# Three-stage software-pipelined perceiver block in raw Bass: latent cross-attention, single-head self-attention and a ternary/4-bit FFN over 16 batch pairs, with hand-written semaphores on all engines

A Trainium2 kernel in raw Bass, reviewed for correctness before it was run.

## The reference

~~~python
import numpy as np
import jax
import jax.numpy as jnp
def _softmax(x, axis=-1):
    return jax.nn.softmax(x, axis=axis)
def _gelu(x):
    return jax.nn.gelu(x, approximate=True)
def _silu(x):
    return jax.nn.silu(x)
def _sigmoid(x):
    return jax.nn.sigmoid(x)
def _layernorm(x, axis=-1, eps=1e-05):
    m = jnp.mean(x, axis=axis, keepdims=True)
    v = jnp.var(x, axis=axis, keepdims=True)
    return (x - m) / jnp.sqrt(v + eps)
def _scatter_add(tgt, idx, src, axis=0):
    return tgt.at[idx].add(src)
def _segment_sum(src, seg, n):
    return jax.ops.segment_sum(src, seg, n)
kernel_name = 'mk_perceiver_d1_seqx_r8_3b9205'
def setup_inputs(seed: int=0):
    np.random.seed(seed)
    _w = jnp.asarray
    def _rec_inputs():
        import jax
        import jax.numpy as jnp
        _rk = jax.random.key(seed)
        x = -0.0003929 + 0.9999 * jax.random.normal(jax.random.fold_in(_rk, 1), (32, 64, 512), jnp.float32)
        _lenS = 64 - jax.random.randint(jax.random.fold_in(_rk, 7), (32,), 0, max(1, 64 // 4) + 1, jnp.int32)
        _lenS2 = 128 - jax.random.randint(jax.random.fold_in(_rk, 8), (32,), 0, max(1, 128 // 4) + 1, jnp.int32)
        _ctx_4096P = jax.random.normal(jax.random.fold_in(_rk, 11), (32, 16, 512), jnp.float32)
        _ctx_4096c = jax.random.dirichlet(jax.random.fold_in(_rk, 511), 0.3 * jnp.ones((16,), jnp.float32), (32, 128))
        _ctx_4096t = jnp.einsum('bsk,bkd->bsd', _ctx_4096c, _ctx_4096P)
        _ctx_4096t = _ctx_4096t * jax.lax.rsqrt(jnp.mean(jnp.square(_ctx_4096t)) + 1e-12) * 0.953939
        ctx_4096 = 2.81802e-05 + 1.00001 * (_ctx_4096t + 0.3 * jax.random.normal(jax.random.fold_in(_rk, 611), (32, 128, 512), jnp.float32))
        return (x, ctx_4096)
    x, ctx_4096 = _rec_inputs()
    def _L0_xattn_setup():
        import jax, jax.numpy as jnp
        import numpy as np
        B, N, NKV = (2, 256, 256)
        E = 512
        H = 16
        HD = E // H
        LQ = E // 8
        LKV = E // 16
        key = jax.random.key(seed)
        ks = jax.random.split(key, 6)
        Q = jax.random.normal(ks[0], (B, N, E), dtype=jnp.float32)
        K = jax.random.normal(ks[1], (B, NKV, E), dtype=jnp.float32)
        Wq_d = jax.random.normal(ks[2], (E, LQ), dtype=jnp.float32) / np.sqrt(E)
        W_qk = jax.random.normal(ks[3], (LQ, H * LKV), dtype=jnp.float32) / np.sqrt(LQ)
        Wkv_d = jax.random.normal(ks[4], (E, LKV), dtype=jnp.float32) / np.sqrt(E)
        Wv_u = jax.random.normal(ks[5], (LKV, H * HD), dtype=jnp.float32) / np.sqrt(LKV)
        return {'Q': Q, 'K': K, 'Wq_d': Wq_d, 'W_qk': W_qk, 'Wkv_d': Wkv_d, 'Wv_u': Wv_u}
    _L0_xattn_all = _L0_xattn_setup()
    _L0_xattn_in = {k: v for k, v in _L0_xattn_all.items() if k in ('Wq_d', 'W_qk', 'Wkv_d', 'Wv_u')}
    del _L0_xattn_all
    def _L0_attn_setup():
        import jax, jax.numpy as jnp
        import numpy as np
        H = 512
        D = H // 4
        key = jax.random.key(seed)
        k1, k2, k3, k4, k5 = jax.random.split(key, 5)
        x = jax.random.normal(k1, (4, 512, H), dtype=jnp.float32)
        s_in = 1.0 / np.sqrt(H)
        Wqkv = jax.random.normal(k2, (H, 3 * D), dtype=jnp.float32) * s_in
        bqkv = jax.random.normal(k3, (3 * D,), dtype=jnp.float32) * 0.01
        Wo = jax.random.normal(k4, (D, H), dtype=jnp.float32) * (1.0 / np.sqrt(D))
        bo = jax.random.normal(k5, (H,), dtype=jnp.float32) * 0.01
        return {'x': x, 'Wqkv': Wqkv, 'bqkv': bqkv, 'Wo': Wo, 'bo': bo}
    _L0_attn_all = _L0_attn_setup()
    _L0_attn_in = {k: v for k, v in _L0_attn_all.items() if k in ('Wqkv', 'bqkv', 'Wo', 'bo')}
    del _L0_attn_all
    def _L0_ffn_setup():
        import jax, jax.numpy as jnp
        import numpy as np
        IN_FEATURES = 512
        OUT_FEATURES = 512
        BATCH, SEQ = (4, 512)
        def hadamard_matrix(size: int) -> np.ndarray:
            h = np.ones((1, 1), dtype=np.float32)
            block = np.array([[1.0, 1.0], [1.0, -1.0]], dtype=np.float32) / np.sqrt(2.0, dtype=np.float32)
            while h.shape[0] < size:
                h = np.kron(block, h).astype(np.float32)
            return h
        def quantize_activations_4bit(x):
            scale = jnp.clip(jax.lax.stop_gradient(jnp.max(jnp.abs(x), axis=-1, keepdims=True)), 1e-05, None) / 7.0
            q = jnp.clip(jnp.round(x / scale), -8.0, 7.0) * scale
            return x + jax.lax.stop_gradient(q - x)
        def ternary_quantize_ste(w):
            scale = jnp.clip(jax.lax.stop_gradient(jnp.mean(jnp.abs(w), axis=1, keepdims=True)), 1e-05, None)
            n = w / scale
            ternary = jnp.where(n > 0.5, 1.0, jnp.where(n < -0.5, -1.0, 0.0))
            q = ternary * scale
            return w + jax.lax.stop_gradient(q - w)
        key = jax.random.key(seed)
        kx, kw = jax.random.split(key)
        x = jax.random.normal(kx, (BATCH, SEQ, IN_FEATURES), dtype=jnp.float32)
        bound = 1.0 / np.sqrt(IN_FEATURES)
        weight = jax.random.uniform(kw, (OUT_FEATURES, IN_FEATURES), minval=-bound, maxval=bound, dtype=jnp.float32)
        hadamard = jnp.asarray(hadamard_matrix(IN_FEATURES))
        return {'x': x, 'weight': weight, 'hadamard': hadamard}
    _L0_ffn_all = _L0_ffn_setup()
    _L0_ffn_in = {k: v for k, v in _L0_ffn_all.items() if k in ('weight', 'hadamard')}
    del _L0_ffn_all
    return {'x': x, 'ctx_4096': ctx_4096, 'L0_xattn_Wq_d': _L0_xattn_in['Wq_d'], 'L0_xattn_W_qk': _L0_xattn_in['W_qk'], 'L0_xattn_Wkv_d': _L0_xattn_in['Wkv_d'], 'L0_xattn_Wv_u': _L0_xattn_in['Wv_u'], 'L0_attn_Wqkv': _L0_attn_in['Wqkv'], 'L0_attn_bqkv': _L0_attn_in['bqkv'], 'L0_attn_Wo': _L0_attn_in['Wo'], 'L0_attn_bo': _L0_attn_in['bo'], 'L0_ffn_weight': _L0_ffn_in['weight'], 'L0_ffn_hadamard': _L0_ffn_in['hadamard']}
def reference(x, ctx_4096, L0_xattn_Wq_d, L0_xattn_W_qk, L0_xattn_Wkv_d, L0_xattn_Wv_u, L0_attn_Wqkv, L0_attn_bqkv, L0_attn_Wo, L0_attn_bo, L0_ffn_weight, L0_ffn_hadamard):
    import jax
    import jax.numpy as jnp
    def _L0_xattn_ref(Q, K, Wq_d, W_qk, Wkv_d, Wv_u):
        import jax, jax.numpy as jnp
        import numpy as np
        B, N, NKV = (2, 256, 256)
        E = 512
        H = 16
        HD = E // H
        LQ = E // 8
        LKV = E // 16
        b, n, _ = Q.shape
        nkv = K.shape[1]
        C_q = Q @ Wq_d
        C_kv = K @ Wkv_d
        CqWqk = (C_q @ W_qk).reshape(b, n, H, LKV)
        scores = jnp.einsum('bnhl,bkl->bhnk', CqWqk, C_kv) / jnp.sqrt(jnp.asarray(LKV, dtype=Q.dtype))
        attn = jax.nn.softmax(scores, axis=-1)
        V_up = (C_kv @ Wv_u).reshape(b, nkv, H, HD)
        out = jnp.einsum('bhnk,bkhd->bnhd', attn, V_up)
        return out.reshape(b, n, H * HD)
    def _L0_attn_ref(x, Wqkv, bqkv, Wo, bo):
        import jax, jax.numpy as jnp
        import numpy as np
        H = 512
        D = H // 4
        B, S, C = x.shape
        d = C // 4
        qkv = jnp.einsum('bsc,cf->bsf', x, Wqkv) + bqkv
        qkv = qkv.reshape(B, S, 3, d)
        q, k, v = (qkv[:, :, 0], qkv[:, :, 1], qkv[:, :, 2])
        scale = 1.0 / jnp.sqrt(jnp.float32(d)).astype(x.dtype)
        attn = jnp.einsum('bqd,bkd->bqk', q, k) * scale
        attn = jax.nn.softmax(attn, axis=-1)
        out = jnp.einsum('bqk,bkd->bqd', attn, v)
        return jnp.einsum('bqd,dc->bqc', out, Wo) + bo
    def _L0_ffn_ref(x, weight, hadamard):
        import jax, jax.numpy as jnp
        import numpy as np
        IN_FEATURES = 512
        OUT_FEATURES = 512
        BATCH, SEQ = (4, 512)
        def hadamard_matrix(size: int) -> np.ndarray:
            h = np.ones((1, 1), dtype=np.float32)
            block = np.array([[1.0, 1.0], [1.0, -1.0]], dtype=np.float32) / np.sqrt(2.0, dtype=np.float32)
            while h.shape[0] < size:
                h = np.kron(block, h).astype(np.float32)
            return h
        def quantize_activations_4bit(x):
            scale = jnp.clip(jax.lax.stop_gradient(jnp.max(jnp.abs(x), axis=-1, keepdims=True)), 1e-05, None) / 7.0
            q = jnp.clip(jnp.round(x / scale), -8.0, 7.0) * scale
            return x + jax.lax.stop_gradient(q - x)
        def ternary_quantize_ste(w):
            scale = jnp.clip(jax.lax.stop_gradient(jnp.mean(jnp.abs(w), axis=1, keepdims=True)), 1e-05, None)
            n = w / scale
            ternary = jnp.where(n > 0.5, 1.0, jnp.where(n < -0.5, -1.0, 0.0))
            q = ternary * scale
            return w + jax.lax.stop_gradient(q - w)
        xh = x @ hadamard
        xq = quantize_activations_4bit(xh)
        wq = ternary_quantize_ste(weight)
        return jnp.einsum('bsd,od->bso', xq, wq)
    x = x + _L0_xattn_ref(_layernorm(x, axis=-1), ctx_4096, L0_xattn_Wq_d, L0_xattn_W_qk, L0_xattn_Wkv_d, L0_xattn_Wv_u)
    x = x + _L0_attn_ref(_layernorm(x, axis=-1), L0_attn_Wqkv, L0_attn_bqkv, L0_attn_Wo, L0_attn_bo)
    x = x + _L0_ffn_ref(_layernorm(x, axis=-1), L0_ffn_weight, L0_ffn_hadamard)
    return x
_drawn_inputs = setup_inputs
def setup_inputs(seed=0):
    import zlib
    import numpy as np
    out = dict(_drawn_inputs(seed))
    spreads = {}
    factors = {'L0_attn_bqkv': 3.173, 'L0_attn_bo': 3.387}
    for name, (base, spread) in spreads.items():
        noise = np.random.default_rng([zlib.crc32(name.encode()), seed]).standard_normal(out[name].shape)
        drawn = base * np.exp(spread * noise) if base else spread * noise
        out[name] = jnp.asarray(drawn.astype(out[name].dtype))
    for name, factor in factors.items():
        out[name] = (out[name] * factor).astype(out[name].dtype)
    return out
~~~

## The kernel

A first version; none has passed the check yet.

The kernel runs the whole layer on one core, two batches (128 tokens) per step, with three pairs in flight: stage A does cross-attention, Bp self-attention and C the quantised FFN. The first LayerNorm is folded away by centring `Wq_d` and putting the reciprocal deviation into the exp scale. The cross-attention softmax denominator comes from a ones column in `ckv_n`, and the value bias is folded into `const_row`. PSUM is split into four score banks and four work banks, and every hand-over is ordered by monotone counters whose wait values follow the loop variable.

~~~python
from contextlib import ExitStack
import numpy as np
import concourse.bass as bass
from concourse import mybir
F32 = mybir.dt.float32
BF16 = mybir.dt.bfloat16
ALU = mybir.AluOpType
ACT = mybir.ActivationFunctionType
AX = mybir.AxisListType
P = 128
B, SQ, SKV, E = 32, 64, 128, 512
PAIRS = B // 2
EC = E // P
NH, LAT = 16, 32
LQ = E // 8
D2 = E // 4
EPS = 1e-5
ROUND = 1.5 * 2.0 ** 23
QMAX, QMIN, FLOOR = 7.0, -8.0, 1e-5
def perceiver_kernel(nc, x_rows, x_cols, ctx_cols, wq_d, w_qk, wkv_d, wv_u, wqkv, bqkv, wo, bo, weight, hadamard, out):
    with ExitStack() as ctx:
        def sb(name, shape, dt=F32):
            return ctx.enter_context(nc.sbuf_tensor(name, shape, dt))
        def sem(name):
            return ctx.enter_context(nc.semaphore(name))
        wq_raw = sb("wq_raw", [P, EC, LQ])
        wq_c = sb("wq_c", [P, EC, LQ])
        wkv4 = sb("wkv4", [P, EC, 4, LAT])
        wqk2 = sb("wqk2", [P, E])
        wv_bd = sb("wv_bd", [P, EC, P])
        wqkv_s = sb("wqkv_s", [P, EC, 3 * D2])
        b_qkv = sb("b_qkv", [P, 3])
        wo_s = sb("wo_s", [P, E])
        bo_row = sb("bo_row", [P, E])
        bv_wide = sb("bv_wide", [P, P])
        const_row = sb("const_row", [P, E])
        had_s = sb("had_s", [P, EC, E])
        w_rows = sb("w_rows", [P, EC, E])
        w_neg = sb("w_neg", [P, E])
        tern = sb("tern", [P, EC, E], BF16)
        tern_t = sb("tern_t", [P, EC, E], BF16)
        w_abs = sb("w_abs", [P, EC])
        w_scale = sb("w_scale", [P, EC])
        w_half = sb("w_half", [P, EC])
        w_nhalf = sb("w_nhalf", [P, EC])
        w_wide = sb("w_wide", [P, EC, P])
        scale_row = sb("scale_row", [P, E])
        ident = sb("ident", [P, P])
        ident_b = sb("ident_b", [P, P], BF16)
        mean_w = sb("mean_w", [P, P])
        power = sb("power", [P, 1])
        xt = sb("xt", [P, 2, EC, P])
        ct = sb("ct", [P, 2, EC, 2 * SKV])
        xr = sb("xr", [P, 2, E])
        stat1 = sb("stat1", [P, 6])
        mv1 = sb("mv1", [P, 2])
        var1 = sb("var1", [P, 1])
        rstd1 = sb("rstd1", [P, 1])
        rstd1_d = sb("rstd1_d", [P, 2])
        cq = sb("cq", [P, P])
        ckv_t = sb("ckv_t", [P, 2, SKV])
        q_t = sb("q_t", [P, 2, EC, SQ])
        ckv_n = sb("ckv_n", [P, 2, LAT + 1])
        mx = sb("mx", [P, 2, 8])
        prob = sb("prob", [P, 2, 8, SKV])
        prob_t = sb("prob_t", [P, 2, 8, P])
        rsum = sb("rsum", [P, 2, 8, 1])
        u_n = sb("u_n", [P, NH * LAT])
        u_t = sb("u_t", [P, EC, P])
        x2 = sb("x2", [P, E])
        stat2 = sb("stat2", [P, 6])
        mv2 = sb("mv2", [P, 2])
        aux2 = sb("aux2", [P, 2])
        rstd2 = sb("rstd2", [P, 1])
        x2n = sb("x2n", [P, E])
        x2b = sb("x2b", [P, E])
        x2t = sb("x2t", [P, EC, P])
        q2 = sb("q2", [P, P])
        k2 = sb("k2", [P, P])
        v2 = sb("v2", [P, P])
        mx2 = sb("mx2", [P, 1])
        s2s = sb("s2s", [P, SQ])
        p2 = sb("p2", [P, P])
        sum2 = sb("sum2", [P, 1])
        rsum2 = sb("rsum2", [P, 1])
        p2t = sb("p2t", [P, P])
        o2t = sb("o2t", [P, P])
        x3 = sb("x3", [P, 2, E])
        stat3 = sb("stat3", [P, 6])
        mv3 = sb("mv3", [P, 2])
        aux3 = sb("aux3", [P, 2])
        rstd3 = sb("rstd3", [P, 1])
        x3n = sb("x3n", [P, E])
        x3t = sb("x3t", [P, EC, P])
        amax = sb("amax", [P, 1])
        qscale = sb("qscale", [P, 1])
        qinv = sb("qinv", [P, 1])
        z = sb("z", [P, E])
        qi = sb("qi", [P, E], BF16)
        qi_t = sb("qi_t", [P, EC, P], BF16)
        prod = sb("prod", [P, E])
        res = sb("res", [P, 2, E])
        ps = ctx.enter_context(nc.psum_tensor("ps", [P, 8, 512], F32))
        W0, W1, W2, W3 = 4, 5, 6, 7
        bank0b = ps[:, W0, :].bitcast(BF16)
        ld_w = {k: sem("ld_" + k) for k in ("wq", "wkv", "wqk", "wv", "wqkv", "b", "wo", "w", "had")}
        ld_xt = [sem(f"ld_xt{i}") for i in range(2)]
        ld_ct = [sem(f"ld_ct{i}") for i in range(2)]
        ld_xr = [sem(f"ld_xr{i}") for i in range(2)]
        stored = [sem(f"stored{i}") for i in range(2)]
        (consts_set, ident_set, zero_wv, mean_made, wq_ready, wabs_done, wscale_done, whalf_done, neg_done,
         tern_done, ternt_made, ternt_read, wide_done, row_made, row_read, cb_made, const_ready, bvw_done) = [sem(n) for n in (
            "consts_set", "ident_set", "zero_wv", "mean_made", "wq_ready", "wabs_done", "wscale_done", "whalf_done",
            "neg_done", "tern_done", "ternt_made", "ternt_read", "wide_done", "row_made", "row_read", "cb_made",
            "const_ready", "bvw_done")]
        names = ("cq", "ckvt", "qt", "ckvn", "s", "u", "ut", "xo", "x2t", "qkv", "s2", "p2t", "o2t", "wo", "x3t",
                 "had", "qit", "int")
        made = {k: sem("made_" + k) for k in names}
        read = {k: sem("read_" + k) for k in names}
        pt_made, pt_read = sem("pt_made"), [sem("pt_read_act"), sem("pt_read_dve")]
        done = {k: sem("done_" + k) for k in (
            "stat1", "mv1", "var1", "rstd1", "rstd1d", "mx", "exp", "rsum", "stat2", "mv2", "aux2", "rstd2", "x2n",
            "x2b", "mx2", "s2s", "exp2", "rsum2", "stat3", "mv3", "aux3", "rstd3", "x3n", "amax", "qscale", "qinv", "z",
            "qi", "res")}
        def after(eng, s, pair, per=1):
            if isinstance(pair, int) and pair < 0:
                return
            eng.wait_ge(s, (pair + 1) * per)
        def settled_count(eng, pair):
            return pair + 1 if isinstance(pair, int) else eng.snap(pair + 1)
        def pipeline(body):
            body(0, 0, 0, True, False, False)
            body(1, 0, 1, True, True, False)
            def steps(eng):
                with eng.Fori(1, PAIRS // 2) as j:
                    body(j * 2, j, 0, True, True, True)
                    body(j * 2 + 1, j, 1, True, True, True)
            return steps, lambda: (body(PAIRS, PAIRS // 2, 0, False, True, True),
                                   body(PAIRS + 1, PAIRS // 2, 1, False, False, True))
        def pt_copy(eng, copy, a, g):
            eng.wait_ge(pt_made, a * 4 + g + 1)
            after(eng, made["u"], a - 1)
            return copy(prob_t[:, g // 2, 4 * (g % 2):4 * (g % 2) + 4, :],
                        ps[:, g, :].rearrange("p (i t) -> p i t", i=4))
        block = ctx.enter_context(nc.Block())
        @block.sync
        def _(sp):
            def load(pair, k, par):
                after(sp, made["cq"], pair - 2)
                sp.dma_start(xt[:, par], x_cols[bass.ds(pair, 1)].rearrange("o p c t -> (o p) c t")).then_inc(ld_xt[par], 16)
                after(sp, made["ckvt"], pair - 2)
                sp.dma_start(ct[:, par], ctx_cols[bass.ds(pair, 1)].rearrange("o p c t -> (o p) c t")).then_inc(ld_ct[par], 16)
                after(sp, read["xo"], pair - 2)
                sp.dma_start(xr[:, par], x_rows[bass.ds(pair, 1)].rearrange("o p e -> (o p) e")).then_inc(ld_xr[par], 16)
            def store(pair, par):
                after(sp, done["res"], pair)
                sp.dma_start(out[bass.ds(pair, 1)].rearrange("o p e -> (o p) e"), res[:, par]).then_inc(stored[par], 16)
            sp.dma_start(wq_raw[:], wq_d.rearrange("(c p) n -> p c n", p=P)).then_inc(ld_w["wq"], 16)
            load(0, 0, 0)
            for r in range(4):
                sp.dma_start(wkv4[:, :, r, :], wkv_d.rearrange("(c p) n -> p c n", p=P)).then_inc(ld_w["wkv"], 16)
            for r in range(2):
                sp.dma_start(wqk2[64 * r:64 * r + 64, :], w_qk).then_inc(ld_w["wqk"], 16)
            sp.wait_ge(zero_wv, 1)
            for r in range(4):
                sp.dma_start(wv_bd[32 * r:32 * r + 32, :, 32 * r:32 * r + 32],
                             wv_u.rearrange("l (c r d) -> l c r d", c=EC, r=4)[:, :, r, :]).then_inc(ld_w["wv"], 16)
            load(1, 0, 1)
            sp.dma_start(w_rows[:], weight.rearrange("(c p) n -> p c n", p=P)).then_inc(ld_w["w"], 16)
            for s in range(3):
                sp.dma_start(b_qkv[:, s:s + 1], bqkv.rearrange("(s p o) -> s p o", p=P, o=1)[s]).then_inc(ld_w["b"], 16)
            sp.dma_start(bo_row[:], bo.rearrange("(o n) -> o n", o=1).to_broadcast([P, E])).then_inc(ld_w["b"], 16)
            sp.dma_start(wo_s[:], wo).then_inc(ld_w["wo"], 16)
            sp.dma_start(wqkv_s[:], wqkv.rearrange("(c p) n -> p c n", p=P)).then_inc(ld_w["wqkv"], 16)
            sp.dma_start(had_s[:], hadamard.rearrange("(c p) n -> p c n", p=P)).then_inc(ld_w["had"], 16)
            with sp.Fori(0, PAIRS // 2 - 1) as j:
                load(j * 2 + 2, j + 1, 0)
                store(j * 2, 0)
                load(j * 2 + 3, j + 1, 1)
                store(j * 2 + 1, 1)
            store(PAIRS - 2, 0)
            store(PAIRS - 1, 1)
            sp.wait_ge(stored[0], 16 * PAIRS // 2)
            sp.wait_ge(stored[1], 16 * PAIRS // 2)
        @block.gpsimd
        def _(pool):
            nc.gpsimd.memset(mean_w[:], 1.0 / E).then_inc(consts_set, 1)
            nc.gpsimd.memset(power[:], -0.5).then_inc(consts_set, 1)
            nc.gpsimd.memset(ckv_n[:], 1.0).then_inc(consts_set, 1)
            nc.gpsimd.memset(wv_bd[:], 0.0).then_inc(zero_wv, 1)
            nc.gpsimd.memset(ident[:], 0.0).then_inc(ident_set, 1)
            nc.gpsimd.memset(ident_b[:], 0.0).then_inc(ident_set, 1)
            nc.gpsimd.memset(p2[:], 0.0).then_inc(consts_set, 1)
            pool.wait_ge(ident_set, 2)
            for m in (ident, ident_b):
                nc.gpsimd.affine_select(out=m[:], in_=m[:], compare_op=ALU.not_equal, fill=1.0, base=0,
                                        pattern=[[-1, P]], channel_multiplier=1).then_inc(ident_set, 1)
            pool.wait_ge(consts_set, 4)
            def body(n, k, par, A, Bp, C):
                a, b, c = n, n - 1, n - 2
                if A:
                    after(pool, done["var1"], a)
                    after(pool, done["rstd1d"], a - 1)
                    nc.gpsimd.tensor_tensor(rstd1[:], var1[:], power[:], ALU.pow).then_inc(done["rstd1"], 1)
                    exps, rstds = settled_count(pool, 2 * a - 1), settled_count(pool, a)
                    pool.wait_ge(consts_set, 4)
                    if not isinstance(a, int) or a > 0:
                        pool.wait_ge(done["exp"], exps)
                    pool.wait_ge(done["rstd1"], rstds)
                    for bb in range(2):
                        for half in range(2):
                            last = nc.gpsimd.tensor_copy(rstd1_d[64 * half:64 * half + 64, bb:bb + 1],
                                                         rstd1[64 * bb:64 * bb + 64, :])
                    last.then_inc(done["rstd1d"], 1)
                if Bp:
                    after(pool, done["aux3"], b)
                    nc.gpsimd.tensor_tensor(rstd3[:], aux3[:, 0:1], power[:], ALU.pow).then_inc(done["rstd3"], 1)
                    after(pool, made["x3t"], b - 1)
                    rstds = settled_count(pool, b)
                    pool.wait_ge(consts_set, 4)
                    pool.wait_ge(done["rstd3"], rstds)
                    nc.gpsimd.tensor_scalar(x3n[:], x3[:, 1 - par], aux3[:, 1:2], rstd3[:], ALU.add, ALU.mult)\
                        .then_inc(done["x3n"], 1)
                if C:
                    after(pool, read["int"], c)
                    if not isinstance(k, int) or k > 1:
                        pool.wait_ge(stored[par], (k - 1) * 16)
                    nc.gpsimd.tensor_tensor(res[:, par], prod[:], x3[:, par], ALU.add).then_inc(done["res"], 1)
                if A:
                    after(pool, done["aux2"], a)
                    nc.gpsimd.tensor_tensor(rstd2[:], aux2[:, 0:1], power[:], ALU.pow).then_inc(done["rstd2"], 1)
                    after(pool, made["x2t"], a - 1)
                    rstds = settled_count(pool, a)
                    pool.wait_ge(consts_set, 4)
                    pool.wait_ge(done["rstd2"], rstds)
                    nc.gpsimd.tensor_scalar(x2n[:], x2[:], aux2[:, 1:2], rstd2[:], ALU.add, ALU.mult)\
                        .then_inc(done["x2n"], 1)
                    if isinstance(a, int) and a == 0:
                        pool.wait_ge(const_ready, 1)
                    after(pool, read["wo"], a - 1)
                    nc.gpsimd.tensor_tensor(x2b[:], x2[:], const_row[:], ALU.add).then_inc(done["x2b"], 1)
            steps, tail = pipeline(body)
            steps(pool)
            tail()
        @block.scalar
        def _(act):
            def copy(dst, src):
                return nc.scalar.activation(dst, src, ACT.Copy)
            def body(n, k, par, A, Bp, C):
                a, b, c = n, n - 1, n - 2
                if A:
                    after(act, made["cq"], a)
                    after(act, made["qt"], a - 1)
                    copy(cq[:], ps[:, W0, 0:P]).then_inc(read["cq"], 1)
                    after(act, made["ckvt"], a)
                    after(act, made["s"], a - 1)
                    copy(ckv_t[:], ps[:, W1, 0:2 * SKV].rearrange("p (b k) -> p b k", b=2)).then_inc(read["ckvt"], 1)
                if Bp:
                    after(act, made["x2t"], b)
                    after(act, made["qkv"], b - 1)
                    copy(x2t[:], ps[:, W2, :].rearrange("p (c t) -> p c t", c=EC)).then_inc(read["x2t"], 1)
                if C:
                    after(act, made["x3t"], c)
                    after(act, made["had"], c - 1)
                    copy(x3t[:], ps[:, W3, :].rearrange("p (c t) -> p c t", c=EC)).then_inc(read["x3t"], 1)
                if Bp:
                    after(act, made["qkv"], b)
                    if isinstance(b, int) and b == 0:
                        act.wait_ge(ld_w["b"], 64)
                    after(act, made["s2"], b - 1)
                    after(act, made["o2t"], b - 1)
                    nc.scalar.activation(q2[:], ps[:, W0, 0:P], ACT.Identity, bias=b_qkv[:, 0:1])
                    nc.scalar.activation(k2[:], ps[:, W0, P:2 * P], ACT.Identity, bias=b_qkv[:, 1:2])
                    copy(v2[:], ps[:, W0, 2 * P:3 * P]).then_inc(read["qkv"], 1)
                if A:
                    after(act, made["qt"], a)
                    after(act, made["s"], a - 1)
                    copy(q_t[:], ps[:, W1, :].rearrange("p (c b q) -> p b c q", c=EC, b=2)).then_inc(read["qt"], 1)
                    after(act, made["ckvn"], a)
                    after(act, made["u"], a - 1)
                    copy(ckv_n[:, :, 0:LAT], ps[:, W2, 0:2 * LAT].rearrange("p (b l) -> p b l", b=2))\
                        .then_inc(read["ckvn"], 1)
                if Bp:
                    after(act, done["s2s"], b)
                    after(act, made["p2t"], b - 1)
                    after(act, done["rsum2"], b - 1)
                    for bb in range(2):
                        h = slice(64 * bb, 64 * bb + 64)
                        last = nc.scalar.activation(p2[h, h], s2s[h, :], ACT.Exp, scale=float(D2) ** -0.5,
                                                    accum_out=sum2[h, :])
                        last.then_inc(done["exp2"], 1)
                    after(act, made["p2t"], b)
                    after(act, made["o2t"], b - 1)
                    copy(p2t[:], ps[:, W0, 0:P]).then_inc(read["p2t"], 1)
                if A:
                    after(act, done["rstd1d"], a)
                    exp_b(act, a, 0)
                if Bp:
                    after(act, made["o2t"], b)
                    after(act, made["wo"], b - 1)
                    copy(o2t[:], ps[:, W2, 0:P]).then_inc(read["o2t"], 1)
                if A:
                    exp_b(act, a, 1)
                    for g in range(3):
                        pt_copy(act, copy, a, g).then_inc(pt_read[0], 1)
                    after(act, made["ut"], a)
                    after(act, made["xo"], a - 1)
                    copy(u_t[:], ps[:, W0, :].rearrange("p (c t) -> p c t", c=EC)).then_inc(read["ut"], 1)
            def exp_b(act, a, bb):
                if isinstance(a, int):
                    act.wait_ge(read["s"], 2 * a + 1 + bb)
                else:
                    act.wait_ge(read["s"], a * 2 + 1 + bb)
                nc.scalar.activation(prob[:, bb], prob[:, bb], ACT.Exp, scale=rstd1_d[:, bb:bb + 1])\
                    .then_inc(done["exp"], 1)
            steps, tail = pipeline(body)
            steps(act)
            tail()
        @block.vector
        def _(dve):
            V = nc.vector
            dve.wait_ge(mean_made, 1)
            V.tensor_tensor(wq_c[:], wq_raw[:], ps[:, W0, 0:LQ].unsqueeze(1).to_broadcast([P, EC, LQ]),
                            ALU.subtract).then_inc(wq_ready, 1)
            dve.wait_ge(ld_w["w"], 16)
            V.tensor_reduce(w_abs[:], w_rows[:], AX.X, ALU.add, apply_absolute_value=True).then_inc(wabs_done, 1)
            dve.wait_ge(wabs_done, 1)
            V.tensor_scalar(w_scale[:], w_abs[:], 1.0 / E, FLOOR, ALU.mult, ALU.max).then_inc(wscale_done, 1)
            dve.wait_ge(wscale_done, 1)
            V.tensor_scalar(w_half[:], w_scale[:], 0.5, None, ALU.mult)
            V.tensor_scalar(w_nhalf[:], w_scale[:], -0.5, None, ALU.mult).then_inc(whalf_done, 1)
            V.tensor_copy(w_wide[:], w_scale[:].unsqueeze(2).to_broadcast([P, EC, P])).then_inc(wide_done, 1)
            dve.wait_ge(whalf_done, 1)
            for c in range(EC):
                V.tensor_scalar(w_neg[:], w_rows[:, c, :], w_nhalf[:, c:c + 1], None, ALU.is_lt).then_inc(neg_done, 1)
                dve.wait_ge(neg_done, c + 1)
                V.scalar_tensor_tensor(tern[:, c, :], w_rows[:, c, :], w_half[:, c:c + 1], w_neg[:], ALU.is_gt,
                                       ALU.subtract).then_inc(tern_done, 1)
            dve.wait_ge(ld_w["b"], 64)
            V.tensor_copy(bv_wide[:], b_qkv[:, 2:3].to_broadcast([P, P])).then_inc(bvw_done, 1)
            for c in range(EC):
                dve.wait_ge(ternt_made, c + 1)
                V.tensor_copy(tern_t[:, c, :], bank0b[:, 0:E] if c % 2 == 0 else ps[:, W1, :].bitcast(BF16)[:, 0:E])\
                    .then_inc(ternt_read, 1)
            dve.wait_ge(row_made, 1)
            V.tensor_copy(scale_row[:], ps[:, W2, :]).then_inc(row_read, 1)
            dve.wait_ge(cb_made, 1)
            V.tensor_tensor(const_row[:], ps[:, W3, :], bo_row[:], ALU.add).then_inc(const_ready, 1)
            def stats(src, stat, mv, aux, key, pair):
                V.bn_stats(stat[:], src).then_inc(done["stat" + key], 1)
                stat_count = settled_count(dve, pair)
                dve.wait_ge(ld_w["w"], 16)
                dve.wait_ge(done["stat" + key], stat_count)
                V.bn_aggr(mv[:], stat[:]).then_inc(done["mv" + key], 1)
                after(dve, done["mv" + key], pair)
                after(dve, done["x" + key + "n"], pair - 1)
                V.tensor_scalar(aux[:, 1:2], mv[:, 0:1], -1.0, None, ALU.mult)
                V.tensor_scalar(aux[:, 0:1], mv[:, 1:2], EPS, None, ALU.add).then_inc(done["aux" + key], 1)
            def body(n, k, par, A, Bp, C):
                a, b, c = n, n - 1, n - 2
                if A:
                    dve.wait_ge(ld_xr[par], (k + 1) * 16)
                    V.bn_stats(stat1[:], xr[:, par]).then_inc(done["stat1"], 1)
                    stat_count = settled_count(dve, a)
                    dve.wait_ge(ld_w["w"], 16)
                    dve.wait_ge(done["stat1"], stat_count)
                    V.bn_aggr(mv1[:], stat1[:]).then_inc(done["mv1"], 1)
                    after(dve, done["mv1"], a)
                    after(dve, done["rstd1"], a - 1)
                    V.tensor_scalar(var1[:], mv1[:, 1:2], EPS, float(LAT), ALU.add, ALU.mult).then_inc(done["var1"], 1)
                if Bp:
                    after(dve, made["s2"], b)
                    V.tensor_reduce(mx2[:], ps[:, W3, 0:SQ], AX.X, ALU.max).then_inc(done["mx2"], 1)
                    after(dve, done["mx2"], b)
                    after(dve, done["exp2"], b - 1, 2)
                    V.tensor_scalar(s2s[:], ps[:, W3, 0:SQ], mx2[:], None, ALU.subtract).then_inc(done["s2s"], 1)
                    after(dve, done["exp2"], b, 2)
                    V.reciprocal(rsum2[:], sum2[:]).then_inc(done["rsum2"], 1)
                if A:
                    after(dve, made["s"], a)
                    for bb in range(2):
                        s_b = ps[:, 0:4, 256 * bb:256 * bb + 256].rearrange("p r (h k) -> p r h k", h=2)
                        V.tensor_reduce(mx[:, bb].rearrange("p (r h) -> p r h", r=4), s_b, AX.X, ALU.max)\
                            .then_inc(done["mx"], 1)
                        dve.wait_ge(done["mx"], a * 2 + 1 + bb)
                        if bb == 0:
                            after(dve, pt_made, a - 1, 4)
                        V.tensor_tensor(prob[:, bb].rearrange("p (r h) k -> p r h k", r=4), s_b,
                                        mx[:, bb].rearrange("p (r h o) -> p r h o", r=4, o=1)
                                        .to_broadcast([P, 4, 2, SKV]), ALU.subtract).then_inc(read["s"], 1)
                if C:
                    after(dve, made["had"], c)
                    V.tensor_reduce(amax[:], ps[:, W1, :], AX.X, ALU.max, apply_absolute_value=True)\
                        .then_inc(done["amax"], 1)
                    after(dve, done["amax"], c)
                    V.tensor_scalar(qscale[:], amax[:], FLOOR, 1.0 / QMAX, ALU.max, ALU.mult)\
                        .then_inc(done["qscale"], 1)
                    after(dve, done["qscale"], c)
                    V.reciprocal(qinv[:], qscale[:]).then_inc(done["qinv"], 1)
                    after(dve, done["qinv"], c)
                    V.tensor_scalar(z[:], ps[:, W1, :], qinv[:], ROUND, ALU.mult, ALU.add).then_inc(read["had"], 1)
                    after(dve, read["had"], c)
                    after(dve, made["qit"], c - 1)
                    V.tensor_scalar(qi[:], z[:], ROUND, QMAX, ALU.subtract, ALU.min).then_inc(done["qi"], 1)
                if Bp:
                    after(dve, made["wo"], b)
                    after(dve, done["x2b"], b)
                    after(dve, done["res"], b - 2)
                    V.scalar_tensor_tensor(x3[:, 1 - par], ps[:, W3, :], rsum2[:], x2b[:], ALU.mult, ALU.add)\
                        .then_inc(read["wo"], 1)
                    after(dve, read["wo"], b)
                if C:
                    after(dve, made["qit"], c)
                    after(dve, made["int"], c - 1)
                    V.tensor_scalar(qi_t[:], bank0b[:, 0:E].rearrange("p (c t) -> p c t", c=EC), QMIN, None, ALU.max)\
                        .then_inc(read["qit"], 1)
                if Bp:
                    stats(x3[:, 1 - par], stat3, mv3, aux3, "3", b)
                if A:
                    pt_copy(dve, V.tensor_copy, a, 3).then_inc(pt_read[1], 1)
                if C:
                    after(dve, made["int"], c)
                    after(dve, done["res"], c - 1)
                    V.scalar_tensor_tensor(prod[:], ps[:, W2, :], qscale[:], scale_row[:], ALU.mult, ALU.mult)\
                        .then_inc(read["int"], 1)
                if A:
                    u = ps[:, W1:W3 + 1:2, 0:8 * (LAT + 1)].rearrange("p b (h l) -> p b h l", h=8)
                    after(dve, made["u"], a)
                    V.reciprocal(rsum[:], u[:, :, :, LAT:LAT + 1]).then_inc(done["rsum"], 1)
                    after(dve, done["rsum"], a)
                    after(dve, made["ut"], a - 1)
                    V.tensor_tensor(u_n[:].rearrange("p (b h l) -> p b h l", b=2, h=8), u[:, :, :, 0:LAT],
                                    rsum[:].to_broadcast([P, 2, 8, LAT]), ALU.mult).then_inc(read["u"], 1)
                    after(dve, made["xo"], a)
                    after(dve, done["x2b"], a - 1)
                    V.tensor_tensor(x2[:], ps[:, W2, :], xr[:, par], ALU.add).then_inc(read["xo"], 1)
                    after(dve, read["xo"], a)
                    stats(x2[:], stat2, mv2, aux2, "2", a)
            steps, tail = pipeline(body)
            steps(dve)
            tail()
        @block.tensor
        def _(pe):
            pe.wait_ge(consts_set, 4)
            pe.wait_ge(ld_w["wq"], 16)
            for c in range(EC):
                mm = pe.matmul(ps[:, W0, 0:LQ], mean_w[:], wq_raw[:, c, :], start=(c == 0), stop=(c == EC - 1))
            mm.then_inc(mean_made, 1)
            pe.wait_ge(ident_set, 4)
            pe.wait_ge(wq_ready, 1)
            for c in range(EC):
                pe.wait_ge(tern_done, EC)
                if c >= 2:
                    pe.wait_ge(ternt_read, c - 1)
                bank = bank0b if c % 2 == 0 else ps[:, W1, :].bitcast(BF16)
                for o in range(EC):
                    mm = pe.transpose(bank[:, o * P:(o + 1) * P], tern[:, o, c * P:(c + 1) * P], ident_b[:])
                mm.then_inc(ternt_made, 1)
            pe.wait_ge(wide_done, 1)
            for o in range(EC):
                mm = pe.matmul(ps[:, W2, o * P:(o + 1) * P], w_wide[:, o, :], ident[:], start=True, stop=True)
            mm.then_inc(row_made, 1)
            pe.wait_ge(bvw_done, 1)
            pe.wait_ge(ld_w["wo"], 16)
            pe.matmul(ps[:, W3, :], bv_wide[:], wo_s[:], start=True, stop=True).then_inc(cb_made, 1)
            pe.wait_ge(ternt_read, EC)
            pe.wait_ge(row_read, 1)
            pe.wait_ge(const_ready, 1)
            for key, count in (("wkv", 4), ("wqk", 2), ("wv", 4)):
                pe.wait_ge(ld_w[key], 16 * count)
            def body(n, k, par, A, Bp, C):
                a, b, c = n, n - 1, n - 2
                if A:
                    pe.wait_ge(ld_xt[par], (k + 1) * 16)
                    after(pe, read["ut"], a - 1)
                    for i in range(2):
                        for t in range(2):
                            ch = 2 * t + i
                            mm = pe.matmul(ps[64 * t:64 * t + 64, W0, 0:P], wq_c[:, ch, :], xt[:, par, ch, :],
                                           start=(i == 0), stop=(i == 1))
                    mm.then_inc(made["cq"], 1)
                    pe.wait_ge(ld_ct[par], (k + 1) * 16)
                    after(pe, read["u"], a - 1)
                    for ch in range(EC):
                        mm = pe.matmul(ps[:, W1, 0:2 * SKV], wkv4[:, ch].rearrange("p r l -> p (r l)"),
                                       ct[:, par, ch, :], start=(ch == 0), stop=(ch == EC - 1))
                    mm.then_inc(made["ckvt"], 1)
                if Bp:
                    after(pe, done["x2n"], b)
                    after(pe, read["xo"], b)
                    for ch in range(EC):
                        mm = pe.transpose(ps[:, W2, ch * P:(ch + 1) * P], x2n[:, ch * P:(ch + 1) * P], ident[:])
                    mm.then_inc(made["x2t"], 1)
                if C:
                    after(pe, done["x3n"], c)
                    after(pe, read["u"], a - 1 if A else PAIRS - 1)
                    after(pe, read["wo"], c)
                    for ch in range(EC):
                        mm = pe.transpose(ps[:, W3, ch * P:(ch + 1) * P], x3n[:, ch * P:(ch + 1) * P], ident[:])
                    mm.then_inc(made["x3t"], 1)
                if Bp:
                    after(pe, read["x2t"], b)
                    if A:
                        after(pe, read["cq"], a)
                    else:
                        after(pe, read["ut"], PAIRS - 1)
                    if isinstance(b, int) and b == 0:
                        pe.wait_ge(ld_w["wqkv"], 16)
                    for s in range(2):
                        for ch in range(EC):
                            pe.matmul(ps[:, W0, s * P:(s + 1) * P], wqkv_s[:, ch, s * P:(s + 1) * P], x2t[:, ch, :],
                                      start=(ch == 0), stop=(ch == EC - 1))
                    for ch in range(EC):
                        mm = pe.matmul(ps[:, W0, 2 * P:3 * P], x2t[:, ch, :], wqkv_s[:, ch, 2 * P:3 * P],
                                       start=(ch == 0), stop=(ch == EC - 1))
                    mm.then_inc(made["qkv"], 1)
                if A:
                    after(pe, read["cq"], a)
                    after(pe, read["ckvt"], a)
                    for ch in range(EC):
                        mm = pe.matmul(ps[:, W1, ch * P:(ch + 1) * P], wqk2[:, ch * P:(ch + 1) * P], cq[:],
                                       start=True, stop=True)
                    mm.then_inc(made["qt"], 1)
                    x2ts = settled_count(pe, b) if Bp else 0
                    pe.wait_ge(ident_set, 4)
                    if Bp:
                        pe.wait_ge(read["x2t"], x2ts)
                    for bb in range(2):
                        mm = pe.transpose(ps[:, W2, bb * LAT:(bb + 1) * LAT], ckv_t[0:LAT, bb, :], ident[0:LAT, 0:LAT])
                    mm.then_inc(made["ckvn"], 1)
                if Bp:
                    after(pe, read["qkv"], b)
                    if C:
                        after(pe, read["x3t"], c)
                    for bb in range(2):
                        h = slice(64 * bb, 64 * bb + 64)
                        mm = pe.matmul(ps[h, W3, 0:SQ], q2[:, h], k2[:, h], start=True, stop=True)
                    mm.then_inc(made["s2"], 1)
                if A:
                    after(pe, read["qt"], a)
                    after(pe, pt_read[0], a - 1, 3)
                    after(pe, pt_read[1], a - 1)
                    for bb in range(2):
                        for h in range(2):
                            for r in range(4):
                                g = slice(32 * r, 32 * r + 32)
                                mm = pe.matmul(ps[:, r, 256 * bb + P * h:256 * bb + P * h + P],
                                               q_t[g, bb, 2 * h:2 * h + 2, :].rearrange("p c q -> p (c q)"),
                                               ckv_t[g, bb, :], start=True, stop=True)
                    mm.then_inc(made["s"], 1)
                if Bp:
                    after(pe, done["exp2"], b, 2)
                    pe.transpose(ps[:, W0, 0:P], p2[:], ident[:]).then_inc(made["p2t"], 1)
                if C:
                    after(pe, read["x3t"], c)
                    if A:
                        after(pe, read["qt"], a)
                    if isinstance(c, int) and c == 0:
                        pass
                    pe.wait_ge(ld_w["had"], 16)
                    for ch in range(EC):
                        mm = pe.matmul(ps[:, W1, :], x3t[:, ch, :], had_s[:, ch, :], start=(ch == 0),
                                       stop=(ch == EC - 1))
                    mm.then_inc(made["had"], 1)
                if Bp:
                    after(pe, read["p2t"], b)
                    if A:
                        after(pe, read["ckvn"], a)
                    pe.matmul(ps[:, W2, 0:P], v2[:], p2t[:], start=True, stop=True).then_inc(made["o2t"], 1)
                    after(pe, read["o2t"], b)
                    after(pe, done["s2s"], b)
                    pe.matmul(ps[:, W3, :], o2t[:], wo_s[:], start=True, stop=True).then_inc(made["wo"], 1)
                if A:
                    after(pe, read["s"], a, 2)
                    for g in range(4):
                        if g % 2 == 0:
                            pe.wait_ge(done["exp"], a * 2 + g // 2 + 1)
                        for i in range(4):
                            mm = pe.transpose(ps[:, g, i * P:(i + 1) * P], prob[:, g // 2, 4 * (g % 2) + i, :], ident[:])
                        mm.then_inc(pt_made, 1)
                if C:
                    after(pe, done["qi"], c)
                    if Bp:
                        after(pe, read["p2t"], b)
                    for ch in range(EC):
                        mm = pe.transpose(bank0b[:, ch * P:(ch + 1) * P], qi[:, ch * P:(ch + 1) * P], ident_b[:])
                    mm.then_inc(made["qit"], 1)
                    after(pe, read["qit"], c)
                    if Bp:
                        after(pe, read["o2t"], b)
                    for ch in range(EC):
                        mm = pe.matmul(ps[:, W2, :], qi_t[:, ch, :], tern_t[:, ch, :], start=(ch == 0),
                                       stop=(ch == EC - 1))
                    mm.then_inc(made["int"], 1)
                if A:
                    after(pe, pt_read[0], a, 3)
                    after(pe, pt_read[1], a)
                    after(pe, read["ckvn"], a)
                    if C:
                        after(pe, read["had"], c)
                    if Bp:
                        after(pe, read["wo"], b)
                    for head in range(NH):
                        ch, r = head // 4, head % 4
                        col = (head % 8) * (LAT + 1)
                        for bb in range(2):
                            mm = pe.matmul(ps[64 * bb:64 * bb + 64, W1 if head < 8 else W3, col:col + LAT + 1],
                                           prob_t[:, bb, 2 * r + ch // 2, 64 * (ch % 2):64 * (ch % 2) + 64],
                                           ckv_n[:, bb, :], start=True, stop=True)
                    mm.then_inc(made["u"], 1)
                    after(pe, read["u"], a)
                    if C:
                        after(pe, read["qit"], c)
                    elif Bp:
                        after(pe, read["p2t"], b)
                    for ch in range(EC):
                        mm = pe.transpose(ps[:, W0, ch * P:(ch + 1) * P], u_n[:, ch * P:(ch + 1) * P], ident[:])
                    mm.then_inc(made["ut"], 1)
                    after(pe, read["ut"], a)
                    if C:
                        after(pe, read["int"], c)
                    elif Bp:
                        after(pe, read["o2t"], b)
                    for ch in range(EC):
                        mm = pe.matmul(ps[:, W2, ch * P:(ch + 1) * P], u_t[:, ch, :], wv_bd[:, ch, :], start=True,
                                       stop=True)
                    mm.then_inc(made["xo"], 1)
            steps, tail = pipeline(body)
            steps(pe)
            tail()
def kernel(x, ctx_4096, L0_xattn_Wq_d, L0_xattn_W_qk, L0_xattn_Wkv_d, L0_xattn_Wv_u, L0_attn_Wqkv, L0_attn_bqkv,
           L0_attn_Wo, L0_attn_bo, L0_ffn_weight, L0_ffn_hadamard):
    import concourse.bacc as bacc
    from concourse.bass_utils import run_bass_kernel_spmd
    x = np.asarray(x)
    cx = np.asarray(ctx_4096)
    x_rows = np.ascontiguousarray(x.reshape(PAIRS, P, E))
    x_cols = np.ascontiguousarray(x.reshape(PAIRS, P, EC, P).transpose(0, 3, 2, 1))
    ctx_cols = np.ascontiguousarray(cx.reshape(PAIRS, 2 * SKV, EC, P).transpose(0, 3, 2, 1))
    named = [("x_rows", x_rows), ("x_cols", x_cols), ("ctx_cols", ctx_cols), ("wq_d", L0_xattn_Wq_d),
             ("w_qk", L0_xattn_W_qk), ("wkv_d", L0_xattn_Wkv_d), ("wv_u", L0_xattn_Wv_u), ("wqkv", L0_attn_Wqkv),
             ("bqkv", L0_attn_bqkv), ("wo", L0_attn_Wo), ("bo", L0_attn_bo), ("weight", L0_ffn_weight),
             ("hadamard", L0_ffn_hadamard)]
    nc = bacc.Bacc("TRN2", target_bir_lowering=False, num_devices=1)
    arrays, args = {}, []
    for name, a in named:
        a = np.ascontiguousarray(a)
        arrays[name] = a
        args.append(nc.dram_tensor(name, a.shape, mybir.dt.from_np(a.dtype), kind="ExternalInput").ap())
    args.append(nc.dram_tensor("y", (PAIRS, P, E), F32, kind="ExternalOutput").ap())
    perceiver_kernel(nc, *args)
    r = run_bass_kernel_spmd(nc, [arrays], core_ids=[0])
    return r.results[0]["y"].reshape(B, SQ, E)
~~~

## The check

The check is the build for the chip, then a run in the instruction-level simulator with its race detector on. The run must end, and the outputs must be finite and agree with the reference within bounds. The ways it can end:

A. it passes
B. a data race: two accesses to the same memory (SBUF, PSUM or DRAM) that nothing orders, a PSUM bank conflict among them
C. a semaphore race: a wait that different increments can meet, or an increment or clear that is not ordered with a wait and can change what the wait sees
D. deadlock or hang: instructions wait on each other for ever, whether the build finds the cycle, the simulator stops, or the run times out
E. NaN or inf turns up in an output or on the way
F. wrong values: finite, but they differ from the reference by more than the check allows
G. a read of memory that was never written or still holds another tile's data, or an access out of bounds
H. the build refuses the kernel: no space, an operand or instruction that the hardware rules do not allow, or a check of the builder such as low-precision accumulation
I. the chip stops the program with an error

## The review, before the run

**Trip counts.** `pipeline` gives A for n=0..15, Bp for b=0..15 and C for c=0..15. In the first looped trip (j=1), values such as `b - 2` and `c - 1` become waits for 0, never negative. Per-pair counts match their waits: `exp2` 2, `read["s"]` 2, `pt_made` 4, `pt_read` 3 from ACT and 1 from DVE. Each `stored` semaphore ends at 8·16 = 128, as awaited. `wkv`, `wv` and `b` wait for 64 and `wqk` for 32, the full totals.

**Work banks.**
- W0 runs cq, qkv, p2t, qit, ut. Each overwrite follows `read["cq"]`, `read["qkv"]`, `read["p2t"]`, `read["qit"]` and `read["ut"]`.
- W1 runs ckvt, qt, had, u, each behind the previous read.
- W2 runs x2t, ckvn, o2t, int, xo, likewise.
- W3 runs x3t, s2, wo, u. The wo matmul waits for `done["s2s"]`, which also covers the `mx2` read.
- At n=16, qkv waits for `read["ut"]` of pair 15 and x3t for `read["u"]` of pair 15.
- At n=17, int(15) overwrites W2 with no direct wait on `read["int"]` of 14. PE waits for `read["qit"]` of 15, which DVE issues after `prod` of 14, so in-order DVE closes it. had(15) over W1 is covered by `done["qi"]` of 14.

**Score banks 0–3.** Transposes wait for both `read["s"]` counts, and new scores wait for both `pt_read` semaphores. Copies 0–2 (ACT) and 3 (DVE) use different banks. Row tile r always writes bank r, so no two row tiles share a bank.

**Accumulation flags.** The cq groups interleave in one bank but sit on partitions 0–63 and 64–127. The Trainium skill's PSUM page clears written-bits per bank and quadrant, so neither start clears the other.

**SBUF reuse.** `prob` waits for `pt_made` of a-1, `prob_t` for `made["u"]`, `rstd1_d` for 2a `exp` counts, and `x3` for `res` of b-2. `x2` waits for `x2b`, `prod` for `res`, `sum2` for `rsum2`, and `xr` for `read["xo"]`. `rsum2` has no explicit wait before `x3`, but later DVE self-waits (`mx` or `amax`) stand between them.

**Same-engine WAR.** `w_neg` is rewritten for c+1 straight after the STT that reads it, with no wait. Read-then-write on one in-order engine should hold. The cross-partition Pool copies of `rstd1` do have a wait.

**Deadlock.** Within a body the chain is s2, s2s, exp2, p2t, then `exp_b` 0, o2t, wo, `exp_b` 1, pt, qit, int, u, ut, xo. Each engine's program order agrees with it. SP holds load(2j+3) behind store(2j), which needs only body 2j+2.

**Layout.** Head 4·ch+r sits at bank r, index 2r+ch//2, rows 64·(ch%2). Scores, `prob_t` and u agree, and `wv_bd` matches. `wqk2` adds the two cq halves. `tern_t` is [d, o].

**Uninitialised reads.** `p2`, `ckv_n` and `wv_bd` are memset first. ACT inherits that ordering through PE's `consts_set` wait or the DMA chain.

**Numerics.** Exp arguments are at most 0 and denominators at least 1. `ROUND` gives nearest-even. Integers are exact in bf16. The reciprocal in place of a division may flip a few 4-bit roundings out of about a million, roughly 0.01 each in the output.

**Hardware rules.** Pool never touches PSUM. Every DVE op has at most one PSUM tensor input, as the PSUM page requires. DVE patterns have at most three free dimensions. SBUF use is about 120 KiB per partition, with about 103 semaphores. K=32 operands start at 0/32/64/96, which the skill's TensorE page allows.

**Least trusted.** The unguarded `w_neg` reuse comes first. Next are builder-side details: `ALU.pow` on Pool, the partition-shifting Pool copies, and `2 * a` on a loop expression where other code writes `a * 2`. None shows a definite fault.

A 62%, B 12%, C 3%, D 5%, E 1%, F 6%, G 2%, H 8%, I 1%.

Forecast: A

## The result

The version failed with a data race.

~~~text
RaceCondition: Single-core race (core 0)
WRITE(w_neg) without proper synchronization with prior op READ(w_neg) which is DVE instruction #8, but this WRITE is only synchronized with DVE instructions through #7.
Prior Instruction I-539 : DVE TensorScalarPtr wait:S[neg_done]>=1 out=[dt.bfloat16@tern_set:[[2048, 128], [1, 512]]] in=[dt.float32@w_rows_set:[[2048, 128], [1, 512]], dt.float32@w_half_set:[[4, 128], [1, 1]], dt.float32@w_neg_set:[[512, 128], [1, 512]]] op0=AluOpType.is_gt reverse0=False op1=AluOpType.subtract reverse1=False apply_transpose=False is_tensor_scalar_addr=False is_scalar_tensor_tensor=True is_tensor_tensor_scan=False negate_second_output=False  update:S[tern_done]++1
Current Instruction I-540 : DVE TensorScalarPtr out=[dt.float32@w_neg_set:[[512, 128], [1, 512]]] in=[dt.float32@w_rows_set+512:[[2048, 128], [1, 512]], dt.float32@w_nhalf_set+1:[[4, 128], [1, 1]]] op0=AluOpType.is_lt reverse0=False op1=AluOpType.bypass reverse1=False apply_transpose=False is_tensor_scalar_addr=False is_scalar_tensor_tensor=False is_tensor_tensor_scan=False negate_second_output=False  update:S[neg_done]++1
~~~

## The repair

A later version passed the same check. Against the failing version:

~~~diff
--- before.py
+++ after.py
@@ -49,6 +49,7 @@
         ident_b = sb("ident_b", [P, P], BF16)
         mean_w = sb("mean_w", [P, P])
         power = sb("power", [P, 1])
+        score_scale = sb("score_scale", [P, 1])
         xt = sb("xt", [P, 2, EC, P])
         ct = sb("ct", [P, 2, EC, 2 * SKV])
         xr = sb("xr", [P, 2, E])
@@ -126,8 +127,6 @@
             if isinstance(pair, int) and pair < 0:
                 return
             eng.wait_ge(s, (pair + 1) * per)
-        def settled_count(eng, pair):
-            return pair + 1 if isinstance(pair, int) else eng.snap(pair + 1)
         def pipeline(body):
             body(0, 0, 0, True, False, False)
             body(1, 0, 1, True, True, False)
@@ -186,6 +185,7 @@
         def _(pool):
             nc.gpsimd.memset(mean_w[:], 1.0 / E).then_inc(consts_set, 1)
             nc.gpsimd.memset(power[:], -0.5).then_inc(consts_set, 1)
+            nc.gpsimd.memset(score_scale[:], float(LAT) ** -0.5).then_inc(consts_set, 1)
             nc.gpsimd.memset(ckv_n[:], 1.0).then_inc(consts_set, 1)
             nc.gpsimd.memset(wv_bd[:], 0.0).then_inc(zero_wv, 1)
             nc.gpsimd.memset(ident[:], 0.0).then_inc(ident_set, 1)
@@ -195,30 +195,27 @@
             for m in (ident, ident_b):
                 nc.gpsimd.affine_select(out=m[:], in_=m[:], compare_op=ALU.not_equal, fill=1.0, base=0,
                                         pattern=[[-1, P]], channel_multiplier=1).then_inc(ident_set, 1)
-            pool.wait_ge(consts_set, 4)
+            pool.wait_ge(consts_set, 5)
             def body(n, k, par, A, Bp, C):
                 a, b, c = n, n - 1, n - 2
                 if A:
                     after(pool, done["var1"], a)
                     after(pool, done["rstd1d"], a - 1)
                     nc.gpsimd.tensor_tensor(rstd1[:], var1[:], power[:], ALU.pow).then_inc(done["rstd1"], 1)
-                    exps, rstds = settled_count(pool, 2 * a - 1), settled_count(pool, a)
-                    pool.wait_ge(consts_set, 4)
-                    if not isinstance(a, int) or a > 0:
-                        pool.wait_ge(done["exp"], exps)
-                    pool.wait_ge(done["rstd1"], rstds)
+                    after(pool, done["rstd1"], a)
+                    after(pool, done["exp"], a - 1, 2)
                     for bb in range(2):
                         for half in range(2):
-                            last = nc.gpsimd.tensor_copy(rstd1_d[64 * half:64 * half + 64, bb:bb + 1],
-                                                         rstd1[64 * bb:64 * bb + 64, :])
+                            rows = slice(64 * bb, 64 * bb + 64)
+                            last = nc.gpsimd.tensor_tensor(rstd1_d[64 * half:64 * half + 64, bb:bb + 1],
+                                                           rstd1[rows, :], score_scale[rows, :], ALU.mult)
                     last.then_inc(done["rstd1d"], 1)
                 if Bp:
                     after(pool, done["aux3"], b)
+                    after(pool, made["x3t"], b - 1)
                     nc.gpsimd.tensor_tensor(rstd3[:], aux3[:, 0:1], power[:], ALU.pow).then_inc(done["rstd3"], 1)
-                    after(pool, made["x3t"], b - 1)
-                    rstds = settled_count(pool, b)
-                    pool.wait_ge(consts_set, 4)
-                    pool.wait_ge(done["rstd3"], rstds)
+                    pool.wait_ge(consts_set, 5)
+                    after(pool, done["rstd3"], b)
                     nc.gpsimd.tensor_scalar(x3n[:], x3[:, 1 - par], aux3[:, 1:2], rstd3[:], ALU.add, ALU.mult)\
                         .then_inc(done["x3n"], 1)
                 if C:
@@ -228,11 +225,10 @@
                     nc.gpsimd.tensor_tensor(res[:, par], prod[:], x3[:, par], ALU.add).then_inc(done["res"], 1)
                 if A:
                     after(pool, done["aux2"], a)
+                    after(pool, made["x2t"], a - 1)
                     nc.gpsimd.tensor_tensor(rstd2[:], aux2[:, 0:1], power[:], ALU.pow).then_inc(done["rstd2"], 1)
-                    after(pool, made["x2t"], a - 1)
-                    rstds = settled_count(pool, a)
-                    pool.wait_ge(consts_set, 4)
-                    pool.wait_ge(done["rstd2"], rstds)
+                    pool.wait_ge(consts_set, 5)
+                    after(pool, done["rstd2"], a)
                     nc.gpsimd.tensor_scalar(x2n[:], x2[:], aux2[:, 1:2], rstd2[:], ALU.add, ALU.mult)\
                         .then_inc(done["x2n"], 1)
                     if isinstance(a, int) and a == 0:
@@ -332,6 +328,8 @@
             V.tensor_copy(w_wide[:], w_scale[:].unsqueeze(2).to_broadcast([P, EC, P])).then_inc(wide_done, 1)
             dve.wait_ge(whalf_done, 1)
             for c in range(EC):
+                if c:
+                    dve.wait_ge(tern_done, c)
                 V.tensor_scalar(w_neg[:], w_rows[:, c, :], w_nhalf[:, c:c + 1], None, ALU.is_lt).then_inc(neg_done, 1)
                 dve.wait_ge(neg_done, c + 1)
                 V.scalar_tensor_tensor(tern[:, c, :], w_rows[:, c, :], w_half[:, c:c + 1], w_neg[:], ALU.is_gt,
@@ -348,9 +346,8 @@
             V.tensor_tensor(const_row[:], ps[:, W3, :], bo_row[:], ALU.add).then_inc(const_ready, 1)
             def stats(src, stat, mv, aux, key, pair):
                 V.bn_stats(stat[:], src).then_inc(done["stat" + key], 1)
-                stat_count = settled_count(dve, pair)
                 dve.wait_ge(ld_w["w"], 16)
-                dve.wait_ge(done["stat" + key], stat_count)
+                after(dve, done["stat" + key], pair)
                 V.bn_aggr(mv[:], stat[:]).then_inc(done["mv" + key], 1)
                 after(dve, done["mv" + key], pair)
                 after(dve, done["x" + key + "n"], pair - 1)
@@ -359,15 +356,15 @@
             def body(n, k, par, A, Bp, C):
                 a, b, c = n, n - 1, n - 2
                 if A:
+                    after(dve, made["cq"], a)
                     dve.wait_ge(ld_xr[par], (k + 1) * 16)
                     V.bn_stats(stat1[:], xr[:, par]).then_inc(done["stat1"], 1)
-                    stat_count = settled_count(dve, a)
                     dve.wait_ge(ld_w["w"], 16)
-                    dve.wait_ge(done["stat1"], stat_count)
+                    after(dve, done["stat1"], a)
                     V.bn_aggr(mv1[:], stat1[:]).then_inc(done["mv1"], 1)
                     after(dve, done["mv1"], a)
                     after(dve, done["rstd1"], a - 1)
-                    V.tensor_scalar(var1[:], mv1[:, 1:2], EPS, float(LAT), ALU.add, ALU.mult).then_inc(done["var1"], 1)
+                    V.tensor_scalar(var1[:], mv1[:, 1:2], EPS, None, ALU.add).then_inc(done["var1"], 1)
                 if Bp:
                     after(dve, made["s2"], b)
                     V.tensor_reduce(mx2[:], ps[:, W3, 0:SQ], AX.X, ALU.max).then_inc(done["mx2"], 1)
@@ -441,7 +438,7 @@
             tail()
         @block.tensor
         def _(pe):
-            pe.wait_ge(consts_set, 4)
+            pe.wait_ge(consts_set, 5)
             pe.wait_ge(ld_w["wq"], 16)
             for c in range(EC):
                 mm = pe.matmul(ps[:, W0, 0:LQ], mean_w[:], wq_raw[:, c, :], start=(c == 0), stop=(c == EC - 1))
@@ -521,10 +518,9 @@
                         mm = pe.matmul(ps[:, W1, ch * P:(ch + 1) * P], wqk2[:, ch * P:(ch + 1) * P], cq[:],
                                        start=True, stop=True)
                     mm.then_inc(made["qt"], 1)
-                    x2ts = settled_count(pe, b) if Bp else 0
                     pe.wait_ge(ident_set, 4)
                     if Bp:
-                        pe.wait_ge(read["x2t"], x2ts)
+                        after(pe, read["x2t"], b)
                     for bb in range(2):
                         mm = pe.transpose(ps[:, W2, bb * LAT:(bb + 1) * LAT], ckv_t[0:LAT, bb, :], ident[0:LAT, 0:LAT])
                     mm.then_inc(made["ckvn"], 1)
~~~

## Which parts matter

Each of these was run through the same check:

- only the part of the repair at lines 231 to 335 (from `nc.gpsimd.tensor_tensor(rstd2[:], aux2[:, 0:1], power[:], ALU.pow).the`) of the failing version: deadlocked ("DeadlockException: Deadlock detected! / simulate(): machine quiescent with 10 timeline(s) still parked — deadlock: /   core 0 I-1051: parked on SemWait { wait: SyncWait { sync_type: semaphore, id: 186, ant_name: Some("done_x2n"), wait_mode: sem_ge_imm, wait_value: Some(1), wait_reg: None }, receive_overhead_ns: 12 }")
- only the part of the repair at lines 351 to 366 (from `stat_count = settled_count(dve, pair)`) of the failing version: failed with a data race, as before
- only the part of the repair at lines 370 to 527 (from `V.tensor_scalar(var1[:], mv1[:, 1:2], EPS, float(LAT), ALU.add, ALU.mu`) of the failing version: deadlocked ("DeadlockException: Deadlock detected! / simulate(): machine quiescent with 22 timeline(s) still parked — deadlock: /   core 0 I-157: parked on SemWait { wait: SyncWait { sync_type: semaphore, id: 176, ant_name: Some("done_var1"), wait_mode: sem_ge_imm, wait_value: Some(1), wait_reg: None }, receive_overhead_ns: 35 }")
- the repair without its part at lines 189 to 198 (from `nc.gpsimd.memset(ckv_n[:], 1.0).then_inc(consts_set, 1)`) of the failing version: deadlocked ("DeadlockException: Deadlock detected! / simulate(): machine quiescent with 27 timeline(s) still parked — deadlock: /   core 0 I-157: parked on SemWait { wait: SyncWait { sync_type: semaphore, id: 176, ant_name: Some("done_var1"), wait_mode: sem_ge_imm, wait_value: Some(1), wait_reg: None }, receive_overhead_ns: 35 }")

## Why

**The fault.** `w_neg` is one buffer used by all four trips of the setup loop `for c in range(EC):` on the Vector engine. Each trip does three things:

- It writes the buffer: `V.tensor_scalar(w_neg[:], ..., ALU.is_lt).then_inc(neg_done, 1)`.
- It waits with `dve.wait_ge(neg_done, c + 1)`.
- It reads the buffer in the `V.scalar_tensor_tensor(tern[:, c, :], ...)` that increments `tern_done`.

The wait orders the read behind the write of the same trip. No wait orders the next trip's write behind that read. In the failing version only the tensor engine waits on `tern_done`.

**The count.** The Vector instructions before the loop are the writes of `wq_c`, `w_abs`, `w_scale`, `w_half`, `w_nhalf` and `w_wide`, numbers 1 to 6. Trip 0 writes `w_neg` as number 7 and reads it as number 8. Trip 1 writes it again as number 9.

The last wait passed before number 9 is `neg_done` at 1, which number 7 raises. The write is therefore "only synchronized with DVE instructions through #7", while the read is "DVE instruction #8". The operands agree. The prior instruction has no offset on `w_rows_set` and the current one has `w_rows_set+512` and `w_nhalf_set+1`, which are `c` = 0 and `c` = 1.

**What removes it.** The repair adds `if c:` and `dve.wait_ge(tern_done, c)` before the write. At trip `c`, trips 0 to `c - 1` have supplied exactly `c` increments, each on the completion of a read. This is a real ordering for trips 1, 2 and 3, not a silenced check.

**What the runs decide.**

- The part at lines 231 to 335 holds this wait and a Pool change. It no longer reports the race.
- It deadlocks on `done_x2n` for its own reason. Pool, in `body(0)` stage A, stops at the new `pool.wait_ge(consts_set, 5)` ahead of the `x2n` instruction. The tensor engine, in `body(1)` stage Bp, stops at `after(pe, done["x2n"], b)`. The tensor engine waits for Pool, and Pool waits for a fifth increment that this part does not contain.
- The tensor engine reaches that place only after `tern_done` has reached `EC`, so the `w_neg` loop had run.
- The part at lines 351 to 366 lacks the wait and fails as before.
- The part at lines 370 to 527, and the repair without lines 189 to 198, both make the tensor engine's first line wait for `consts_set` at 5 with only four increments. The Vector engine's first line then waits for `mean_made`, and Pool waits for `done["var1"]` in `body(0)`. The `w_neg` loop is never reached, so these two deadlocks say nothing about the race.

**What has nothing to do with it.**

- `score_scale` moves the factor 32^-0.5 from before the power to after it.
- The 4-to-5 changes in `consts_set` follow from its added memset.
- Replacing `settled_count` by `after` leaves every awaited value the same; for example `settled_count(pool, 2 * a - 1)` is 2a, and so is `after(pool, done["exp"], a - 1, 2)`.
- The moved `made["x2t"]` and `made["x3t"]` waits and the added `made["cq"]` wait do not touch `w_neg`.

**Not settled.** No run shows the failing version with only the `tern_done` wait added. That is the smallest repair the evidence supports for this race (not run). Whether some other edit in the repair was also needed to pass is open.

## On a chip

The runs show only that the checker objects; harm on a chip is neither shown nor excluded. The Trainium skill's VectorE page reports measured stale data for a read after a write on this engine with no semaphore between, and says that an instruction which is not held may start before the earlier one has drained. It gives no measurement for a write after a read, which is the case here.

## The review in hindsight

The review found the exact place and still chose A. It wrote that `w_neg` "is rewritten for c+1 straight after the STT that reads it, with no wait", then closed the point with "Read-then-write on one in-order engine should hold." It also put this reuse first under "Least trusted", with 12% on B.

The step that failed was taking issue order on one engine as an ordering the race detector accepts. No line of the Vector engine's code supports that. The option it was judging asked for two accesses "that nothing orders".

The loop itself pointed the other way. It waits on `neg_done`, a semaphore raised by the same engine, so the code already treats Vector issue order as insufficient for a read after a write. A few lines earlier the review closed `rsum2` by looking for Vector self-waits, but for `w_neg` it noted that there was no wait and did not require one. Counting would have settled it: the last wait before trip 1's write covers number 7, and the read is number 8. `tern_done` was already incremented by that read and was not awaited by the Vector engine.

## What to carry to other kernels

In hand-synchronised code, check the reuse of a scratch buffer on the same engine in both directions: the read after the write and the next trip's write after the read. Number the engine's instructions, find the highest one covered by a wait that has already passed, and compare it with the last reader. When a part of a change raises a wait count, keep the matching increment with it, since three of the partial runs here deadlocked on a fifth increment of `consts_set` that never came.
